# A change to a kernel

A Trainium2 kernel in raw Bass. Each change is traced through the code before it is run; then its result is given, and at the end why.

## The inputs

The reference program's inputs, by name, type and shape:

~~~text
x: float32 [1250, 1024]
src: int32 [40000]
dst: int32 [40000]
L0_gnn_W1: float32 [1024, 1500]
L0_gnn_b1: float32 [1500]
L0_gnn_W2: float32 [1500, 1024]
L0_gnn_b2: float32 [1024]
L0_ffn_W: float32 [1024, 1024]
L0_ffn_Wp: float32 [256, 1024]
L0_ffn_bp: float32 [256]
L0_ffn_sim: float32 [256, 4]
L0_ffn_temp: float32 [1]
L0_ffn_Wd0: float32 [1, 1024]
L0_ffn_Wu0: float32 [1024, 1]
L0_ffn_Wd1: float32 [2, 1024]
L0_ffn_Wu1: float32 [1024, 2]
L0_ffn_Wd2: float32 [4, 1024]
L0_ffn_Wu2: float32 [1024, 4]
L0_ffn_Wd3: float32 [8, 1024]
L0_ffn_Wu3: float32 [1024, 8]
~~~

## The kernel

This version passes the check below. Parts that the changes do not touch are left out, as marked.

~~~python
from contextlib import ExitStack
from math import sqrt
import numpy as np
import concourse.bass as bass
from concourse import mybir
ALU = mybir.AluOpType
ACT = mybir.ActivationFunctionType
F32 = mybir.dt.float32
F16 = mybir.dt.float16
I32 = mybir.dt.int32
AX_X = mybir.AxisListType.X
P = 128
N = 1250
D = 1024
MID = 1500
E = 40000
PROJ = 256
RANKS = (1, 2, 4, 8)
NEXP = len(RANKS)
R = sum(RANKS)
PD = PROJ + R
CLAMP_MAX = float(np.log(1.0 / 0.01))
NT = -(-N // P)
FT = D // P
MT = -(-MID // P)
W = 32
NWIN = NT * P // W
WPT = P // W
KEYS = NT * W
NCH = -(-E // P)
CG = -(-NCH // P)
CROWS = CG * P
DSPLIT = [(0, 417), (417, 417), (834, 416)]
MIDP = MT * P
HALF = MIDP // 2
GP = 96
X_SCALE = 1024.0
T1_SCALE = 8.0
KG = 4
KRING = 16
SRING = 32
SLOTS = MT + 1
def rows(t, n):
    return min(P, n - t * P)
def window_slots():
    out = []
    for w in range(NWIN):
        u0, u1 = (min(1.0, sqrt(v * W / N)) for v in (w, w + 1))
        p = u1 - u0
        out.append(int(E * p + 5 * sqrt(E * p * (1 - p)) + P - 2) // P + 1)
    return out
WSLOTS = window_slots()
WFIRST = [sum(WSLOTS[:w]) for w in range(NWIN + 1)]
NSLOT = WFIRST[NWIN]
assert NSLOT <= 512
NG = -(-NSLOT // KG)
NBLK = -(-NSLOT // P)
REST_WINS = [w for w in range(NWIN) if P * WSLOTS[w] + 1 > 2048]
REST_TILES = 1 + max(REST_WINS) // WPT
assert REST_WINS == list(range(WPT * REST_TILES))
FSLOT = 24
NF = -(-NSLOT // FSLOT)
AHEAD = 5
def feature_pieces(i):
    out, c, end = [], i * FSLOT, min((i + 1) * FSLOT, NSLOT)
    while c < end:
        n = min(end - c, P - c % P)
        out.append((c // P, c % P, n, (c - i * FSLOT) * P))
        c += n
    return out
DEG_AT, ROOT_AT, SCALE_AT, SOURCE_AT, LO_AT = ({NWIN: []} for _ in range(5))
for g in range(NT):
    w0 = WPT * g + WPT + 1
    for table, w in ((DEG_AT, w0), (ROOT_AT, w0 + 1), (SCALE_AT, max(w0 + 3, 18 + g // 3)),
                     (SOURCE_AT, max(w0 + 3, 19 + 2 * g)), (LO_AT, max(w0 + 5, 22 + 2 * g))):
        table.setdefault(min(w, NWIN), []).append(g)
SQ_A = 8
SQ_AT = {29 + i: (i,) for i in range(SQ_A)}
W1_AT = {f: range(3 * (f - 2), min(3 * (f - 1), 2 * FT)) for f in range(2, FT)}
W2_AT = {7: (0, 1, 2), 8: (3, 4, 5), 9: (6, 7, 8), 10: (9, 10), 11: (11,)}
def build(nc, x, src_rows, dst_rows, ranges, line, member, W1, b1, W2, b2, WT, WpdT, bp, simT, temp, WuT, out):
    with ExitStack() as ctx:
        def sb(name, shape, dt):
            return ctx.enter_context(nc.sbuf_tensor(name, shape, dt))
        def sem(name):
            return ctx.enter_context(nc.semaphore(name))
        adj = sb("adj", [P, NT, NT * P], F16)
        arena2 = sb("arena2", [P, 2 * NT * D + NT * NT * P], F16)
        arena3 = sb("arena3", [P, SLOTS * 2048], F16)
        arena4 = sb("arena4", [P, 2 * NT * D], F16)
        class Carve:
            def __init__(self, arena, size):
                self.arena, self.at, self.size = arena, 0, size
            def take(self, n, dt=F16):
                words = n * (2 if dt != F16 else 1)
                v = self.arena[:, self.at:self.at + words]
                self.at += words
                assert self.at <= self.size, (self.at, self.size)
                return v if dt == F16 else v.bitcast(dt)
        A2, A3, A4 = 2 * NT * D + NT * NT * P, SLOTS * 2048, 2 * NT * D
        c = Carve(arena2, A2)
        xs_hi = c.take(NT * D).rearrange("p (t f) -> p t f", t=NT)
        xs_lo = c.take(NT * D).rearrange("p (t f) -> p t f", t=NT)
        adj_rest = c.take(NT * NT * P).rearrange("p (t d) -> p t d", t=NT)
# ... lines 105 to 111 left out
        x_raw = c.take(NT * D, F32).rearrange("p (t f) -> p t f", t=NT)
# ... lines 113 to 175 left out
        def col(n):
            used_cols[0] += n
            assert used_cols[0] <= 176
            return cols[:, used_cols[0] - n:used_cols[0]]
        cmin, cmax, bcol, badc = col(CG), col(CG), col(2), col(2)
        xsum, xss, nmean, rstd = col(NT), col(NT), col(NT), col(NT)
        sdeg, isd, xscale, xbias = col(NT), col(NT), col(NT), col(NT)
# ... lines 183 to 187 left out
        def sm(n):
            used_small[0] += n
            assert used_small[0] <= 320
            return small[:, used_small[0] - n:used_small[0]]
# ... lines 192 to 197 left out
        stats, mv, lnr = sm(12), sm(2), sm(4)
        W1_, B1_, T1_, W2_, H_, PD_, WW_, WU_ = range(8)
        Z_, G_ = B1_, T1_
        C_H, C_P, C_B, C_L = range(4)
# ... lines 202 to 205 left out
        bank = [ctx.enter_context(nc.psum_tensor(f"bank{i}", [P, 512], F32)) for i in range(8)]
        rest_dram = nc.dram_tensor("adj_rest_dram", (P, NT * NT * P), F16, kind="Internal").ap()
        S = {}
        class Sems:
            def __getitem__(self, name):
                if name not in S:
                    S[name] = sem(name)
                return S[name]
        S_ = Sems()
        x_in = [sem(f"x_in{t}") for t in range(NT)]
# ... lines 216 to 220 left out
            def __init__(self, eng, s):
                self.eng, self.s, self.n = eng, S_[s], 0
            def __call__(self, ins):
                self.n += 1
                ins.then_inc(self.s, 1)
                self.eng.wait_ge(self.s, self.n)
# ... lines 227 to 239 left out
        def stage_freed(eng, i):
            if loads[i][0] == "sq":
                eng.wait_ge(S_["stage_sq"], squares[i + 1])
            else:
                eng.wait_ge(S_["stage_lo"], i + 1 - squares[i + 1])
        def places(a, k, c0):
            if a == "W1":
                v = arena3[:, :].rearrange("p (s h k n) -> p s h k n", s=SLOTS, h=2, k=FT)
                q = slice(1 + c0 // P, 1 + (c0 + HALF) // P)
                return v[:, q, 0, k, :], v[:, q, 1, k, :], W1_
            if a == "W2":
                return w2_slot[k][:, 0, :], w2_slot[k][:, 1, :], W2_
            if a == "Wpd":
                return wpd_hi[:, k, :], wpd_lo[:, k, :], PD_
            return w_hi[:, k, :], w_lo[:, k, :], WW_
        NCONST = 17
        block = ctx.enter_context(nc.Block())
        @block.sync
        def _(sp):
# ... lines 259 to 263 left out
            for t in range(NT):
                m = rows(t, N)
                sp.dma_start(x_raw[0:m, t, :], x[t * P:t * P + m, :]).then_inc(x_in[t], 16)
            for i, (kind, a, k, c0, n) in enumerate(loads):
                if i >= 2:
# ... lines 269 to 273 left out
        def _(gp):
# ... lines 275 to 289 left out
                gp.memset(o, v).then_inc(S_["consts"], 1)
            gp.wait_ge(S_["consts"], NCONST - 1)
            gp.memset(eps_c, 1e-5).then_inc(S_["consts"], 1)
            gp.dma_start(b1c, b1).then_inc(S_["b1_in"], 16)
            gp.memset(feat_rows, 1.0).then_inc(S_["feat_ones"], 1)
            gp.wait_ge(S_["feat_ones"], 1)
            rest_f32 = adj_rest.rearrange("p t d -> p (t d)").bitcast(F32)
            gp.memset(rest_f32, 0.0).then_inc(S_["rest_zero"], 1)
            gp.wait_ge(S_["flag_set"], 1)
            bad = gp.value_load(flag_i[0:1, 0:1], min_val=0, max_val=2 * NWIN)
            with gp.If(bad == 0):
                for i in range(NF):
                    if i >= 2:
                        gp.wait_ge(S_["score_made"], FSLOT // KG * (i - 1))
                    for b, r0, n, at in feature_pieces(i):
                        gp.wait_ge(S_["feat_out"], b + 1)
                        for k in range(3):
                            gp.dma_start(feat_rows[k:k + 1, i % 2, at:at + n * P], feat_blk[r0:r0 + n, b, k, :])\
                                .then_inc(feat_in[i % 2], 16)
                gp.wait_ge(S_["rest_made"], len(REST_WINS))
            with gp.Else():
                gp.wait_ge(S_["rest_made"], NWIN)
            gp.wait_ge(S_["rest_zero"], 1)
            gp.dma_start(rest_dram, adj_rest.rearrange("p t d -> p (t d)")).then_inc(S_["spilled"], 16)
            gp.wait_ge(S_["t1_lo"], 3 * FT)
            gp.dma_start(row_bc[:, 0:D], b2.partition_broadcast(P)).then_inc(S_["b2_in"], 16)
            gp.wait_ge(S_["z_mm"], NT)
            for t in range(NT):
                m = rows(t, N)
# ... lines 319 to 322 left out
            for t in range(NT):
                m = rows(t, N)
                gp.wait_ge(xr_in[t], 16)
                gp.tensor_tensor(x2[0:m, t, :], x2[0:m, t, :], row_bc[0:m, 0:D], ALU.add).then_inc(S_["x2_b"], 1)
            gp.wait_ge(S_["x2_b"], NT)
            gp.dma_start(sim_bc[:], simT.partition_broadcast(P)).then_inc(S_["sim_in"], 16)
# ... lines 329 to 343 left out
        def _(dve):
            V = nc.vector
# ... lines 346 to 361 left out
            V.tensor_tensor(feat[:, :, 0, :], sq_i, src_i, ALU.subtract)
            V.tensor_scalar(keys[:, 1], win_i, float(KEYS), None, ALU.mult).then_inc(S_["keys_ready"], 1)
            dve.wait_ge(S_["range_done"], 1)
            q = slice(0, NWIN)
# ... lines 366 to 385 left out
            def scale_source(g, link):
                dve.wait_ge(S_["sdeg_done"], g + 1)
                V.tensor_scalar(sdeg[:, g:g + 1], sdeg[:, g:g + 1], 1.0, None, ALU.max)
                link(V.tensor_scalar(degv[:, g:g + 1], degv[:, g:g + 1], 1.0, None, ALU.max))
                invert_root(sdeg[:, g:g + 1], degv[:, g:g + 1], isd[:, g:g + 1], ntmp, link)
                link(V.scalar_tensor_tensor(xscale[:, g:g + 1], isd[:, g:g + 1], X_SCALE, rstd2[:, g:g + 1],
                                            ALU.mult, ALU.mult))
                V.tensor_tensor(xbias[:, g:g + 1], xscale[:, g:g + 1], nmean[:, g:g + 1], ALU.mult)\
                    .then_inc(S_["isd_done"], 1)
            def source_lo(g):
                m = rows(g, N)
                dve.wait_ge(S_["xhi_made"], g + 1)
                V.tensor_tensor(xs_lo[0:m, g, :], x_raw[0:m, g, :], xs_hi[0:m, g, :], ALU.subtract)\
                    .then_inc(S_["xlo_made"], 1)
            def invert_root(root, square, out, tmp, link):
                link(V.reciprocal(out, root))
                link(V.tensor_tensor(tmp, out, out, ALU.mult))
                link(V.tensor_tensor(tmp, tmp, square, ALU.mult))
                link(V.tensor_scalar(tmp, tmp, -0.5, 1.5, ALU.mult, ALU.add))
                link(V.tensor_tensor(out, out, tmp, ALU.mult))
            def invert_std(link):
                dve.wait_ge(S_["x_std"], 1)
                link(V.tensor_scalar(xss, xss, 1.0 / D, 1e-5, ALU.mult, ALU.add))
                invert_root(rstd, xss, rstd2, xsum, link)
            def short_path():
                link = Link(dve, "link_fast")
                dve.wait_ge(S_["turned"], 1)
                V.tensor_copy(key_col[:, 0:NSLOT], bank[4][:, 0:NSLOT]).then_inc(S_["turned_used"], 1)
                dve.wait_ge(S_["turned_used"], 1)
                for w in range(NWIN):
                    for n in range(WFIRST[w], WFIRST[w + 1]):
                        if n % KG == 0 and n >= KRING:
                            dve.wait_ge(S_["key_used"], (n - KRING) // KG + 1)
                        ins = V.tensor_scalar(key_hot[:, n % KRING, :], iota16[:], float(KEYS * w),
                                              key_col[:, n:n + 1], ALU.add, ALU.is_equal)
                        if n % KG == KG - 1 or n == NSLOT - 1:
                            ins.then_inc(S_["key_made"], 1)
                    if w == 13:
                        invert_std(link)
                    for g in SCALE_AT.get(w, ()):
                        scale_source(g, link)
                    for g in LO_AT.get(w, ()):
                        source_lo(g)
                for g in SCALE_AT[NWIN]:
                    scale_source(g, link)
                    if g >= 1 and g - 1 in LO_AT[NWIN]:
                        source_lo(g - 1)
                source_lo(NT - 1)
            def long_path():
                link = Link(dve, "link_slow")
                for i, c in enumerate((key_col, src_col)):
                    dve.wait_ge(S_["turned"], i + 1)
                    V.tensor_copy(c[:, 0:CROWS], bank[4 + i][:, 0:CROWS]).then_inc(S_["turned_used"], 1)
                dve.wait_ge(S_["turned_used"], 2)
                with dve.Fori(0, NWIN) as w:
                    with dve.Fori(0, NCH) as c:
                        dve.wait_ge(S_["slow_used"], w * NCH + c + 1)
                        V.tensor_scalar(src_hot[:, 0, :], iota16[:, 0:P], src_col[:, bass.ds(c, 1)], None, ALU.is_equal)
                        V.tensor_scalar(key_hot[:, 0, :], iota16[:], win_key[:, bass.ds(w, 1)],
                                        key_col[:, bass.ds(c, 1)], ALU.add, ALU.is_equal)\
                            .then_inc(S_["slow_made"], 1)
                invert_std(link)
                for g in range(NT):
                    scale_source(g, link)
                for g in range(NT):
                    source_lo(g)
            bad = dve.value_load(flag_i[0:1, 0:1], min_val=0, max_val=2 * NWIN)
            with dve.If(bad == 0):
                short_path()
            with dve.Else():
                long_path()
            link(V.tensor_scalar(xss, sdeg, 45.0, None, ALU.is_gt))
            V.tensor_reduce(bigc[:, 0:1], xss, AX_X, ALU.max).then_inc(S_["big_col"], 1)
            for j in range(3):
                if j == 2:
# ... lines 461 to 468 left out
            def pow2(cs, link):
                link(V.tensor_scalar(bound[:, cs], bound[:, cs], 1e-30, None, ALU.max))
                link(V.tensor_scalar(ipw.bitcast(I32)[:, cs], bound.bitcast(I32)[:, cs], 0x7F800000, None,
                                     ALU.bitwise_and))
                link(V.tensor_scalar(pw.bitcast(I32)[:, cs], ipw.bitcast(I32)[:, cs], -1.0, float(268 << 23),
                                     ALU.mult, ALU.add))
                link(V.tensor_scalar(ipw.bitcast(I32)[:, cs], ipw.bitcast(I32)[:, cs], float(-(14 << 23)), None,
                                     ALU.add))
            def split_lo(i):
                kind, a, k, c0, n = loads[i]
                m = rows(k, nrows[a])
                dve.wait_ge(S_["stage_hi"], i + 1 - squares[i + 1])
                hi, lo, p = places(a, k, c0)
                src = stage[0:m, i % 2, 0:n]
                if a == "W1":
                    src = src.rearrange("p (s n) -> p s n", n=P)
                V.scalar_tensor_tensor(lo[0:m], src, pw[0:m, p:p + 1], hi[0:m], ALU.mult, ALU.subtract)\
                    .then_inc(S_["stage_lo"], 1)
            def norms_ready(n):
                dve.wait_ge(S_["norm_done"], n)
            def t1_val(i):
                f, (n0, n) = i // 3, DSPLIT[i % 3]
                if i % 3 == 0:
                    dve.wait_ge(S_["t1_mm"], f + 1)
                if i == 0:
                    dve.wait_ge(S_["bcast_used"], 3)
                if i >= 2:
                    dve.wait_ge(S_["t1_lo"], i - 1)
                V.tensor_tensor(val[:, i % 2, 0:n], bank[3 * (f % 2) + i % 3][:, 0:n], row_bc[:, n0:n0 + n], ALU.mult)\
                    .then_inc(S_["t1_val"], 1)
            def t1_lo(i):
                f, (n0, n) = i // 3, DSPLIT[i % 3]
                dve.wait_ge(S_["t1_hi"], i + 1)
                V.tensor_tensor(t1T[1][:, f, n0:n0 + n], val[:, i % 2, 0:n], t1T[0][:, f, n0:n0 + n], ALU.subtract)\
                    .then_inc(S_["t1_lo"], 1)
# ... lines 504 to 527 left out
            for mt in range(MT):
                m = rows(mt, MID)
                for j in range(3):
                    i, (n0, n) = 3 * mt + j, DSPLIT[j]
                    dve.wait_ge(S_["h_hi"], i + 1)
                    V.tensor_tensor(hT[1][0:m, mt, n0:n0 + n], val[0:m, i % 2, 0:n], hT[0][0:m, mt, n0:n0 + n],
                                    ALU.subtract).then_inc(S_["h_lo"], 1)
                if mt == 6:
                    norms_ready(3)
# ... lines 537 to 550 left out
            for t in range(NT):
                m = rows(t, N)
                for j in range(2):
                    i = 2 * t + j
                    dve.wait_ge(S_["z_hi"], i + 1)
                    V.tensor_tensor(z[1][0:m, t, j * 512:(j + 1) * 512], val[0:m, i % 2, :],
                                    z[0][0:m, t, j * 512:(j + 1) * 512], ALU.subtract).then_inc(S_["z_lo"], 1)
            norms_ready(5)
            link(V.tensor_copy(bound[:, PD_:WW_ + 1], norms[:, PD_:WW_ + 1]))
# ... lines 560 to 565 left out
            def x2_tile(t):
# ... lines 567 to 578 left out
                link(ins)
                V.bn_aggr(mv[0:m, :], stats[0:m, :].rearrange("p (a b) -> p a b", a=2)).then_inc(S_["ln_var"], 1)
                dve.wait_ge(S_["ln_std"], t + 1)
                link(V.tensor_scalar(mv[0:m, 1:2], mv[0:m, 1:2], 1e-5, None, ALU.add))
# ... lines 583 to 586 left out
            def yT_lo_tile(t):
                m = rows(t, N)
                for j in range(2):
                    dve.wait_ge(S_["yt_hi"], 2 * t + j + 1)
                    V.tensor_tensor(yT_lo[:, 4 * j:4 * j + 4, t * P:t * P + m],
                                    bank[6 + j][:, :].rearrange("p (k d) -> p k d", k=4)[:, :, 0:m],
                                    yT_hi[:, 4 * j:4 * j + 4, t * P:t * P + m], ALU.subtract)\
                        .then_inc(S_["yt_lo"], 1)
# ... lines 595 to 614 left out
            for t in range(NT):
# ... lines 616 to 620 left out
                V.scalar_tensor_tensor(pr[t % 2][0:m, :], b[0:m, 0:PROJ], coef[0:m, C_P:C_P + 1], bp_bc[0:m, :],
                                       ALU.mult, ALU.add).then_inc(S_["p_val"], 1)
                V.tensor_scalar(down[0:m, t, :], b[0:m, PROJ:PD], coef[0:m, C_P:C_P + 1], None, ALU.mult)\
                    .then_inc(S_["p_used"], 1)
# ... lines 625 to 634 left out
            def each(v):
                return v.unsqueeze(2).to_broadcast([P, NT, NEXP])
# ... lines 637 to 641 left out
            link(V.tensor_reduce(gmax, logit, AX_X, ALU.max))
            V.tensor_tensor(logit, logit, each(gmax), ALU.subtract).then_inc(S_["exp_in"], 1)
            dve.wait_ge(S_["exp_out"], 1)
            link(V.tensor_reduce(gsum, ex, AX_X, ALU.add))
# ... lines 646 to 663 left out
            link(V.tensor_copy(g_rows[:, :, 0:R], gated))
            V.tensor_tensor(g_rows[:, :, 64:64 + R], gated, g_rows[:, :, 0:R], ALU.subtract).then_inc(S_["g_made"], 1)
            norms_ready(6)
            link(V.tensor_copy(bound[:, WU_:WU_ + 1], norms[:, WU_:WU_ + 1]))
# ... lines 668 to 670 left out
            link(V.tensor_copy(wu[0:GP, :], wu_raw[0:GP, :]))
            V.tensor_tensor(wu[32:64, :], wu_raw[32:64, :], wu[32:64, :], ALU.subtract).then_inc(S_["wu_done"], 1)
            dve.wait_ge(S_["gt_mm"], 1)
            for j in range(2):
# ... lines 675 to 677 left out
            for t in range(NT):
# ... lines 679 to 683 left out
                for j in range(2):
                    V.scalar_tensor_tensor(res[t % 2][0:m, j * 512:(j + 1) * 512], bank[q + j][0:m, :],
                                           coef[0:m, C_B:C_B + 1], x2[0:m, t, j * 512:(j + 1) * 512],
                                           ALU.mult, ALU.add).then_inc(S_["res_half"], 1)
                dve.wait_ge(S_["res_half"], 2 * t + 2)
                for j in range(2):
# ... lines 690 to 694 left out
        def _(act):
            A = nc.scalar.activation
            link = Link(act, "link_a")
            last_note = [None]
            def note_free():
                if last_note[0]:
                    act.wait_ge(S_[last_note[0][0]], last_note[0][1])
            def noted(name, value):
                last_note[0] = (name, value)
            def x_stats(t, link):
                m = rows(t, N)
                act.wait_ge(x_in[t], 16)
                if t == 0:
                    act.wait_ge(S_["consts"], NCONST)
                link(A(junk[0:m, :], x_raw[0:m, t, :], ACT.Copy, accum_out=xsum[0:m, t:t + 1]))
                link(A(nmean[0:m, t:t + 1], xsum[0:m, t:t + 1], ACT.Copy, scale=-1.0 / D))
                link(A(junk[0:m, :], x_raw[0:m, t, :], ACT.Square, bias=nmean[0:m, t:t + 1],
                       accum_out=xss[0:m, t:t + 1]))
            def x_std():
                A(rstd, xss, ACT.Sqrt, bias=eps_c, scale=1.0 / D).then_inc(S_["x_std"], 1)
            def square(i):
                kind, a, k, c0, n = loads[i]
                m = rows(k, nrows[a])
                ss = {"W1": w1_ss, "W2": w2_ss, "W": w_ss, "Wpd": wpd_ss}[a]
                q = 2 * k + c0 // HALF if a == "W1" else k
                act.wait_ge(stage_in[i % 2], 16 * (i // 2 + 1))
                note_free()
                A(junk[0:m, 0:n], stage[0:m, i % 2, 0:n], ACT.Square, accum_out=ss[0:m, q:q + 1])\
                    .then_inc(S_["stage_sq"], 1)
                noted("stage_sq", squares[i + 1])
            def add_up(q, v):
                note_free()
                last_note[0] = None
                return A(junk[:, 0:v.shape[1]], v, ACT.Copy, accum_out=sums[:, q:q + 1])
            def norm(n, q0, q1):
                act.wait_ge(S_["norm_sum"], n)
                A(norms[:, q0:q1], bank[7][:, 0:q1 - q0], ACT.Sqrt).then_inc(S_["norm_done"], 1)
            def split_hi(i):
                kind, a, k, c0, n = loads[i]
                m = rows(k, nrows[a])
                act.wait_ge(stage_in[i % 2], 16 * (i // 2 + 1))
                hi, lo, p = places(a, k, c0)
                src = stage[0:m, i % 2, 0:n]
                if a == "W1":
                    src = src.rearrange("p (s n) -> p s n", n=P)
                A(hi[0:m], src, ACT.Copy, scale=pw[0:m, p:p + 1]).then_inc(S_["stage_hi"], 1)
            def degree_root(g):
                act.wait_ge(S_["deg_done"], g + 1)
                A(degv[:, g:g + 1], bank[7][:, g:g + 1], ACT.Copy)
                A(sdeg[:, g:g + 1], bank[7][:, g:g + 1], ACT.Sqrt).then_inc(S_["sdeg_done"], 1)
            def source(g, link):
                m = rows(g, N)
                act.wait_ge(S_["isd_done"], g + 1)
                link(A(x_raw[0:m, g, :], x_raw[0:m, g, :], ACT.Identity, bias=xbias[0:m, g:g + 1],
                       scale=xscale[0:m, g:g + 1]))
                A(xs_hi[0:m, g, :], x_raw[0:m, g, :], ACT.Copy).then_inc(S_["xhi_made"], 1)
            def take(w, j=None):
                act.wait_ge(S_["win_done"], w + 1)
                b = bank[w % WPT if j is None else j]
                A(adj[:, :, bass.ds(w * W, W)], b[:, 0:KEYS].rearrange("p (t d) -> p t d", t=NT), ACT.Copy)\
                    .then_inc(S_["adj_made"], 1)
            def take_rest(w, j=None):
                act.wait_ge(S_["sub_done"], w + 1)
                b = bank[w % WPT if j is None else j]
                A(adj_rest[:, :, bass.ds(w * W, W)], b[:, 0:KEYS].rearrange("p (t d) -> p t d", t=NT), ACT.Copy)\
                    .then_inc(S_["rest_made"], 1)
            act.wait_ge(S_["flag_set"], 1)
            bad = act.value_load(flag_i[0:1, 0:1], min_val=0, max_val=2 * NWIN)
            with act.If(bad == 0):
                flink = Link(act, "link_fast_a")
                def source_hots(g):
                    n = min(KG, NSLOT - KG * g)
                    if g * KG >= SRING:
                        act.wait_ge(S_["key_used"], g - SRING // KG + 1)
                    act.wait_ge(S_["score_made"], g + 1)
                    q = KG * g % SRING
                    A(src_hot[:, q:q + n, :].rearrange("p s n -> p (s n)"), bank[5 + g % 2][:, 0:n * P], ACT.Relu)\
                        .then_inc(S_["src_made"], 1)
                for b in range(NBLK):
                    m = rows(b, NSLOT)
                    act.wait_ge(S_["feat_mm"], b + 1)
                    A(feat_blk[0:m, b].rearrange("p k e -> p (k e)"), bank[b][0:m, 0:3 * P], ACT.Copy)\
                        .then_inc(S_["feat_out"], 1)
                for g in range(AHEAD):
                    source_hots(g)
                for w in range(NWIN):
                    for n in range(WFIRST[w], WFIRST[w + 1]):
                        if n % KG == 0 and n // KG + AHEAD < NG:
                            source_hots(n // KG + AHEAD)
                    take(w)
                    if w - 1 in REST_WINS:
                        act.wait_ge(S_["rest_zero"], 1)
                        take_rest(w - 1)
                    if w < NT:
                        x_stats(w, flink)
                    if w == NT:
                        x_std()
                    for i in SQ_AT.get(w, ()):
                        square(i)
                    for g in ROOT_AT.get(w, ()):
                        degree_root(g)
                    for g in SOURCE_AT.get(w, ()):
                        source(g, flink)
                for g in ROOT_AT[NWIN]:
                    degree_root(g)
                for g in SOURCE_AT[NWIN]:
                    source(g, flink)
                note_free()
            with act.Else():
                last_note[0] = None
                slink = Link(act, "link_slow_a")
                act.wait_ge(S_["rest_zero"], 1)
                with act.Fori(0, NT) as g:
                    for j in range(WPT):
                        take(WPT * g + j, j)
                        take_rest(WPT * g + j, j)
                for t in range(NT):
                    x_stats(t, slink)
                x_std()
                for i in range(SQ_A):
                    square(i)
                for g in range(NT):
                    degree_root(g)
                for g in range(NT):
                    source(g, slink)
                note_free()
            last_note[0] = None
            for j in range(3):
                act.wait_ge(S_["bcast_made"], j + 1)
                n = min(512, NT * P - 512 * j)
                A(row_bc[:, 512 * j:512 * j + n], bank[6 + j % 2][:, 0:n], ACT.Copy, scale=T1_SCALE / X_SCALE)\
                    .then_inc(S_["bcast_used"], 1)
            for i in range(SQ_A, 2 * FT):
                square(i)
            link(add_up(W1_, w1_ss))
# ... lines 830 to 855 left out
            for mt in range(MT):
# ... lines 857 to 861 left out
                for j in range(3):
# ... lines 863 to 865 left out
                    A(val[0:m, i % 2, 0:n], bank[3 * (mt % 2) + j][0:m, 0:n], ACT.Relu, bias=b1s[0:m, mt:mt + 1],
                      scale=coef[0:m, C_H:C_H + 1]).then_inc(S_["h_val"], 1)
                    act.wait_ge(S_["h_val"], i + 1)
                    A(hT[0][0:m, mt, n0:n0 + n], val[0:m, i % 2, 0:n], ACT.Copy).then_inc(S_["h_hi"], 1)
# ... lines 870 to 919 left out
            def yT_hi_tile(t):
                m = rows(t, N)
                for j in range(2):
                    act.wait_ge(S_["yt_mm"], 2 * t + j + 1)
                    A(yT_hi[:, 4 * j:4 * j + 4, t * P:t * P + m],
                      bank[6 + j][:, :].rearrange("p (k d) -> p k d", k=4)[:, :, 0:m], ACT.Copy)\
                        .then_inc(S_["yt_hi"], 1)
            npd = [i for i, l in enumerate(loads) if l[0] == "split" and l[1] == "Wpd"]
            for t in range(NT):
                m = rows(t, N)
                act.wait_ge(S_["ln_var"], t + 1)
                A(lnr[0:m, 0:1], mv[0:m, 1:2], ACT.Sqrt, bias=eps_c[0:m, :]).then_inc(S_["ln_std"], 1)
                act.wait_ge(S_["ln_coef"], t + 1)
                if t == 0:
# ... lines 934 to 936 left out
                A(val[0:m, :, :].rearrange("p a b -> p (a b)"), x2[0:m, t, :], ACT.Identity, bias=lnr[0:m, 3:4],
                  scale=lnr[0:m, 2:3]).then_inc(S_["y_made"], 1)
                if t >= 1:
                    yT_hi_tile(t - 1)
# ... lines 941 to 975 left out
        def _(pe):
            T = nc.tensor
# ... lines 978 to 991 left out
            def close_window(j, t):
                T.matmul(bank[j][:, bass.ds(t * W, W)], ident16[:], ident16[:, j * W:(j + 1) * W],
                         start=False, stop=True, skip_group_check=True).then_inc(S_["win_done"], 1)
            def open_window(j):
                T.matmul(bank[j][:, 0:W], ident16[:], zero16[:], start=True, stop=False, skip_group_check=True)
            def subtract(w, j):
                pe.wait_ge(S_["adj_made"], w + 1)
                T.matmul(bank[j][:, 0:KEYS], minus16[:], adj[:, :, bass.ds(w * W, W)], start=False, stop=True,
                         skip_group_check=True).then_inc(S_["sub_done"], 1)
            def degrees(g, parts):
                if len(parts) == 2:
                    pe.wait_ge(S_["rest_made"], WPT * (g + 1))
                else:
                    pe.wait_ge(S_["adj_made"], WPT * (g + 1))
                if g:
                    pe.wait_ge(S_["sdeg_done"], g)
                for i, a in enumerate(parts):
                    for t in range(NT):
                        ins = T.matmul(bank[7][:, g:g + 1], a[:, t, g * P:(g + 1) * P], ones16[:, 0:1],
                                       start=(i == 0 and t == 0), stop=(i == len(parts) - 1 and t == NT - 1))
                ins.then_inc(S_["deg_done"], 1)
            pe.wait_ge(S_["flag_set"], 1)
            bad = pe.value_load(flag_i[0:1, 0:1], min_val=0, max_val=2 * NWIN)
            with pe.If(bad == 0):
                def gather_features(b):
                    m = rows(b, NSLOT)
                    for j in range(CG):
                        ins = T.matmul(bank[b][0:m, 0:3 * P], pick_slot[:, j, b * P:b * P + m],
                                       feat[:, j].rearrange("p k e -> p (k e)"), start=(j == 0), stop=(j == CG - 1))
                    ins.then_inc(S_["feat_mm"], 1)
                feat_count = [0, 0]
                def scores(g):
                    i = KG * g // FSLOT
                    if KG * g % FSLOT == 0:
                        feat_count[i % 2] += 3 * len(feature_pieces(i))
                        pe.wait_ge(feat_in[i % 2], 16 * feat_count[i % 2])
                    if g >= 2:
                        pe.wait_ge(S_["src_made"], g - 1)
                    for c in range(KG * g, min(KG * g + KG, NSLOT)):
                        q = c % KG * P
                        f = (c - i * FSLOT) * P
                        ins = T.matmul(bank[5 + g % 2][:, q:q + P], feat_rows[:, i % 2, f:f + P], line16[:],
                                       start=True, stop=True)
                    ins.then_inc(S_["score_made"], 1)
# ... lines 1036 to 1049 left out
                for w in range(NWIN):
                    j = w % WPT
                    if w >= WPT:
                        pe.wait_ge(S_["adj_made"], w - WPT + 1)
                        if w - WPT in REST_WINS:
                            pe.wait_ge(S_["rest_made"], w - WPT + 1)
                    for n in range(WFIRST[w], WFIRST[w + 1]):
                        if n % KG == 0:
                            if n // KG + AHEAD < NG:
                                scores(n // KG + AHEAD)
                            pe.wait_ge(S_["src_made"], n // KG + 1)
                            pe.wait_ge(S_["key_made"], n // KG + 1)
                        ins = T.matmul(bank[j][:, 0:KEYS], src_hot[:, n % SRING, :], key_hot[:, n % KRING, :],
                                       start=(n == WFIRST[w]), stop=False, skip_group_check=True)
                        if n % KG == KG - 1:
                            ins.then_inc(S_["key_used"], 1)
                    close_window(j, w // WPT)
                    if w - 1 in REST_WINS:
                        subtract(w - 1, (w - 1) % WPT)
                    for g in DEG_AT.get(w, ()):
                        degrees(g, (adj, adj_rest) if g < REST_TILES else (adj,))
                for g in DEG_AT[NWIN]:
                    degrees(g, (adj,))
                pe.wait_ge(S_["rest_zero"], 1)
                pe.wait_ge(S_["adj_made"], NWIN)
                pe.wait_ge(S_["rest_made"], len(REST_WINS))
            with pe.Else():
                pe.wait_ge(S_["keys_ready"], 1)
# ... lines 1078 to 1085 left out
                def slow_windows(g):
                    for j in range(WPT):
                        w = WPT * g + j
                        open_window(j)
                        with pe.Fori(0, NCH) as c:
                            pe.wait_ge(S_["slow_made"], w * NCH + c + 1)
                            T.matmul(bank[j][:, 0:KEYS], src_hot[:, 0, :], key_hot[:, 0, :], start=False, stop=True,
                                     skip_group_check=True).then_inc(S_["slow_used"], 1)
                        close_window(j, g)
                        subtract(w, j)
                slow_windows(0)
                with pe.Fori(1, NT) as g:
                    pe.wait_ge(S_["rest_made"], WPT * g)
                    slow_windows(g)
                for g in range(NT):
                    degrees(g, (adj, adj_rest))
                pe.wait_ge(S_["rest_made"], NWIN)
            def norm_mm(n, q0, q1):
                pe.wait_ge(S_["norm_in"], n)
                if n == 1:
                    pe.wait_ge(S_["bcast_used"], 3)
                else:
                    pe.wait_ge(S_["norm_done"], n - 1)
                T.matmul(bank[7][:, 0:q1 - q0], ones[:], sums[:, q0:q1], start=True, stop=True)\
                    .then_inc(S_["norm_sum"], 1)
            def t1_group(f, t, last=False):
                m = rows(t, N)
                for p, xp in enumerate((xs_hi, xs_lo)):
                    for j, (n0, n) in enumerate(DSPLIT):
                        ins = T.matmul(bank[3 * (f % 2) + j][:, 0:n], xp[0:m, t, f * P:(f + 1) * P],
                                       adj[0:m, t, n0:n0 + n], start=(t == 0 and p == 0), stop=(last and p == 1),
                                       skip_group_check=True)
                return ins
            def t1_rest(f):
                with pe.If(big > 0):
                    for t in range(NT):
                        m = rows(t, N)
                        for xp in (xs_hi, xs_lo):
                            for j, (n0, n) in enumerate(DSPLIT):
                                T.matmul(bank[3 * (f % 2) + j][:, 0:n], xp[0:m, t, f * P:(f + 1) * P],
                                         adj_rest[0:m, t, n0:n0 + n], start=False, stop=False, skip_group_check=True)
            big = None
            for f in range(FT):
                if f >= 2:
                    pe.wait_ge(S_["t1_val"], 3 * (f - 1))
                for t in range(NT):
                    if f == 0:
                        pe.wait_ge(S_["xlo_made"], t + 1)
                    if t == NT - 1:
                        if f == 0:
# ... lines 1136 to 1173 left out
            for t in range(NT):
# ... lines 1175 to 1179 left out
                for k in range(MT):
                    K = rows(k, MID)
# ... lines 1182 to 1193 left out
            def turn(t):
                m = rows(t, N)
                pe.wait_ge(S_["y_made"], t + 1)
                for j in range(2):
                    if t >= 1:
                        pe.wait_ge(S_["yt_lo"], 2 * (t - 1) + j + 1)
                    for i in range(4):
                        k = 4 * j + i
                        ins = T.transpose(bank[6 + j][:, i * P:i * P + m], val[0:m, k // 4, i * P:(i + 1) * P],
                                          ident[0:m, 0:m])
                    ins.then_inc(S_["yt_mm"], 1)
            def conv2(t, s, a, first, last):
                m, K = rows(t, N), rows(s, N)
                for p in range(2):
                    for j in range(2):
                        ins = T.matmul(bank[2 * (t % 3) + j][0:m, :], a[0:K, s, t * P:t * P + m],
                                       z[p][0:K, s, j * 512:(j + 1) * 512], start=(first and p == 0),
                                       stop=(last and p == 1), skip_group_check=True)
                return ins
            pe.wait_ge(S_["norm_done"], 5)
            for t in range(NT):
                if t < 3:
                    pe.wait_ge(S_["z_val"], 2 * (NT - 2 + min(t, 2)) if t else 2 * NT - 4)
                else:
                    pe.wait_ge(S_["x2_done"], t - 2)
# ... lines 1219 to 1230 left out
            def project(t):
                m = rows(t, N)
                b = bank[(t + 2) % 6]
                pe.wait_ge(S_["x2_done"], min(NT, 8 + t // 2))
                if t >= 6:
                    pe.wait_ge(S_["p_used"], t - 5)
                pe.wait_ge(S_["yt_lo"], 2 * t + 2)
                for k in range(FT):
                    for q, (yp, wp) in enumerate(((yT_hi, wpd_hi), (yT_hi, wpd_lo), (yT_lo, wpd_hi))):
                        ins = T.matmul(b[0:m, 0:PD], yp[:, k, t * P:t * P + m], wp[:, k, :],
                                       start=(k == 0 and q == 0), stop=(k == FT - 1 and q == 2))
                ins.then_inc(S_["p_mm"], 1)
# ... lines 1243 to 1276 left out
def square_line():
    l = np.arange(P)
    out = np.zeros((P, P), np.float16)
    out[0], out[1], out[2], out[3], out[4] = -1, -1, 2 * l, -(l * l // 16 * 16), 1 - l * l % 16
    return out
def slot_members():
    out = np.zeros((NWIN + 1, NSLOT), np.float16)
    for w in range(NWIN):
        out[w, WFIRST[w]:WFIRST[w + 1]] = 1
        out[NWIN, WFIRST[w]:WFIRST[w + 1]] = np.arange(WSLOTS[w])
    return out
def kernel(**inputs):
# ... lines 1289 to 1311 left out
    args = [nc.dram_tensor("in_" + k, v.shape, mybir.dt.from_np(v.dtype), kind="ExternalInput").ap()
            for k, v in arrays.items()]
    o = nc.dram_tensor("out", (N, D), F32, kind="ExternalOutput").ap()
# ... lines 1315 to 1318 left out
~~~

## The check

Each version is built for the chip and then run in the instruction-level simulator with its race detector on. The run must end, and the outputs must be finite and agree with the reference within bounds. A version can fail by a data race, a semaphore race, a deadlock, NaN or inf, wrong values, a read of memory that it has not written, or a refusal by the build. The simulator fills memory that was never written with NaN and refuses most reads of bytes that still belong to an earlier tile. The race detector takes semaphore waits and drains, with what follows from them, as order. Queue order serves between TensorE's matmuls and transposes, except in the row-tile case below; on another engine it does not order a compute instruction's write after an earlier compute instruction's read, whatever the distance. It also counts as data races, when nothing orders them, two engines on one PSUM bank and 32-partition quadrant, reads included; two matmuls from different row tiles of one tiling mode into one bank and quadrant; and two Pool instructions in which different Q7 cores both read or both write the same 16 partitions, the cores being counted from each operand's start partition. A wait on an engine's compute instruction covers its earlier compute instructions. Most reads of SBUF or PSUM bytes last written under another tensor's name are refused, padding included.

## Change 1, to the kernel above

~~~diff
--- before.py
+++ after.py
@@ -68,14 +68,26 @@
         out.append((c // P, c % P, n, (c - i * FSLOT) * P))
         c += n
     return out
-DEG_AT, ROOT_AT, SCALE_AT, SOURCE_AT, LO_AT = ({NWIN: []} for _ in range(5))
-for g in range(NT):
-    w0 = WPT * g + WPT + 1
-    for table, w in ((DEG_AT, w0), (ROOT_AT, w0 + 1), (SCALE_AT, max(w0 + 3, 18 + g // 3)),
-                     (SOURCE_AT, max(w0 + 3, 19 + 2 * g)), (LO_AT, max(w0 + 5, 22 + 2 * g))):
-        table.setdefault(min(w, NWIN), []).append(g)
-SQ_A = 8
-SQ_AT = {29 + i: (i,) for i in range(SQ_A)}
+def by_group(pairs):
+    out = {NG: []}
+    for group, item in pairs:
+        out.setdefault(min(group, NG), []).append(item)
+    return out
+def tile_ends(tiles, later):
+    return [(WFIRST[WPT * g + WPT + (g < REST_TILES)] // KG + later, g) for g in tiles]
+ACT_STATS = 7
+STATS_AT = by_group((2 + 2 * t, t) for t in range(ACT_STATS))
+BN_AT = by_group((6 + 4 * (t - ACT_STATS), t) for t in range(ACT_STATS, NT))
+STD_AT, INVERT_AT = 20, 23
+DEG_AT = by_group(tile_ends(range(NT), 3))
+ROOT_AT = by_group(tile_ends(range(NT), 4))
+SCALE_AT = by_group(tile_ends(range(NT), 9))
+HI_AT = by_group(tile_ends(range(NT), 8))
+LO_AT = {}
+for group, g in tile_ends(range(NT), 10):
+    LO_AT.setdefault(min(NF - 1, group // (FSLOT // KG) + 1), []).append(g)
+SQ_A = 4
+SQ_AT = by_group((70 + 8 * i, i) for i in range(SQ_A))
 W1_AT = {f: range(3 * (f - 2), min(3 * (f - 1), 2 * FT)) for f in range(2, FT)}
 W2_AT = {7: (0, 1, 2), 8: (3, 4, 5), 9: (6, 7, 8), 10: (9, 10), 11: (11,)}
 def build(nc, x, src_rows, dst_rows, ranges, line, member, W1, b1, W2, b2, WT, WpdT, bp, simT, temp, WuT, out):
@@ -293,6 +305,11 @@
             gp.dma_start(b1c, b1).then_inc(S_["b1_in"], 16)
             gp.memset(feat_rows, 1.0).then_inc(S_["feat_ones"], 1)
             gp.wait_ge(S_["feat_ones"], 1)
+            def source_lo(g):
+                m = rows(g, N)
+                gp.wait_ge(S_["xhi_made"], g + 1)
+                gp.tensor_tensor(xs_lo[0:m, g, :], x_raw[0:m, g, :], xs_hi[0:m, g, :], ALU.subtract)\
+                    .then_inc(S_["xlo_made"], 1)
             rest_f32 = adj_rest.rearrange("p t d -> p (t d)").bitcast(F32)
             gp.memset(rest_f32, 0.0).then_inc(S_["rest_zero"], 1)
             gp.wait_ge(S_["flag_set"], 1)
@@ -306,9 +323,13 @@
                         for k in range(3):
                             gp.dma_start(feat_rows[k:k + 1, i % 2, at:at + n * P], feat_blk[r0:r0 + n, b, k, :])\
                                 .then_inc(feat_in[i % 2], 16)
+                    for g in LO_AT.get(i, ()):
+                        source_lo(g)
                 gp.wait_ge(S_["rest_made"], len(REST_WINS))
             with gp.Else():
                 gp.wait_ge(S_["rest_made"], NWIN)
+                for g in range(NT):
+                    source_lo(g)
             gp.wait_ge(S_["rest_zero"], 1)
             gp.dma_start(rest_dram, adj_rest.rearrange("p t d -> p (t d)")).then_inc(S_["spilled"], 16)
             gp.wait_ge(S_["t1_lo"], 3 * FT)
@@ -390,19 +411,25 @@
                 invert_root(sdeg[:, g:g + 1], degv[:, g:g + 1], isd[:, g:g + 1], ntmp, link)
                 link(V.scalar_tensor_tensor(xscale[:, g:g + 1], isd[:, g:g + 1], X_SCALE, rstd2[:, g:g + 1],
                                             ALU.mult, ALU.mult))
-                V.tensor_tensor(xbias[:, g:g + 1], xscale[:, g:g + 1], nmean[:, g:g + 1], ALU.mult)\
-                    .then_inc(S_["isd_done"], 1)
-            def source_lo(g):
+                link(V.tensor_tensor(xbias[:, g:g + 1], xscale[:, g:g + 1], nmean[:, g:g + 1], ALU.mult))
                 m = rows(g, N)
-                dve.wait_ge(S_["xhi_made"], g + 1)
-                V.tensor_tensor(xs_lo[0:m, g, :], x_raw[0:m, g, :], xs_hi[0:m, g, :], ALU.subtract)\
-                    .then_inc(S_["xlo_made"], 1)
+                V.tensor_scalar(x_raw[0:m, g, :], x_raw[0:m, g, :], xscale[0:m, g:g + 1], xbias[0:m, g:g + 1],
+                                ALU.mult, ALU.add).then_inc(S_["xval_made"], 1)
             def invert_root(root, square, out, tmp, link):
                 link(V.reciprocal(out, root))
                 link(V.tensor_tensor(tmp, out, out, ALU.mult))
                 link(V.tensor_tensor(tmp, tmp, square, ALU.mult))
                 link(V.tensor_scalar(tmp, tmp, -0.5, 1.5, ALU.mult, ALU.add))
                 link(V.tensor_tensor(out, out, tmp, ALU.mult))
+            def x_stats(t, link):
+                m = rows(t, N)
+                dve.wait_ge(x_in[t], 16)
+                for j in range(2):
+                    ins = V.bn_stats(stats[0:m, 6 * j:6 * j + 6], x_raw[0:m, t, j * 512:(j + 1) * 512])
+                link(ins)
+                link(V.bn_aggr(mv[0:m, :], stats[0:m, :].rearrange("p (a b) -> p a b", a=2)))
+                V.tensor_scalar(nmean[0:m, t:t + 1], mv[0:m, 0:1], -1.0, None, ALU.mult)
+                V.tensor_scalar(xss[0:m, t:t + 1], mv[0:m, 1:2], float(D), None, ALU.mult).then_inc(S_["bn_made"], 1)
             def invert_std(link):
                 dve.wait_ge(S_["x_std"], 1)
                 link(V.tensor_scalar(xss, xss, 1.0 / D, 1e-5, ALU.mult, ALU.add))
@@ -414,23 +441,21 @@
                 dve.wait_ge(S_["turned_used"], 1)
                 for w in range(NWIN):
                     for n in range(WFIRST[w], WFIRST[w + 1]):
+                        if n % KG == 0:
+                            for t in BN_AT.get(n // KG, ()):
+                                x_stats(t, link)
+                            if n // KG == INVERT_AT:
+                                invert_std(link)
+                            for g in SCALE_AT.get(n // KG, ()):
+                                scale_source(g, link)
                         if n % KG == 0 and n >= KRING:
                             dve.wait_ge(S_["key_used"], (n - KRING) // KG + 1)
                         ins = V.tensor_scalar(key_hot[:, n % KRING, :], iota16[:], float(KEYS * w),
                                               key_col[:, n:n + 1], ALU.add, ALU.is_equal)
                         if n % KG == KG - 1 or n == NSLOT - 1:
                             ins.then_inc(S_["key_made"], 1)
-                    if w == 13:
-                        invert_std(link)
-                    for g in SCALE_AT.get(w, ()):
-                        scale_source(g, link)
-                    for g in LO_AT.get(w, ()):
-                        source_lo(g)
-                for g in SCALE_AT[NWIN]:
+                for g in SCALE_AT[NG]:
                     scale_source(g, link)
-                    if g >= 1 and g - 1 in LO_AT[NWIN]:
-                        source_lo(g - 1)
-                source_lo(NT - 1)
             def long_path():
                 link = Link(dve, "link_slow")
                 for i, c in enumerate((key_col, src_col)):
@@ -444,11 +469,11 @@
                         V.tensor_scalar(key_hot[:, 0, :], iota16[:], win_key[:, bass.ds(w, 1)],
                                         key_col[:, bass.ds(c, 1)], ALU.add, ALU.is_equal)\
                             .then_inc(S_["slow_made"], 1)
+                for t in range(ACT_STATS, NT):
+                    x_stats(t, link)
                 invert_std(link)
                 for g in range(NT):
                     scale_source(g, link)
-                for g in range(NT):
-                    source_lo(g)
             bad = dve.value_load(flag_i[0:1, 0:1], min_val=0, max_val=2 * NWIN)
             with dve.If(bad == 0):
                 short_path()
@@ -711,6 +736,7 @@
                 link(A(junk[0:m, :], x_raw[0:m, t, :], ACT.Square, bias=nmean[0:m, t:t + 1],
                        accum_out=xss[0:m, t:t + 1]))
             def x_std():
+                act.wait_ge(S_["bn_made"], NT - ACT_STATS)
                 A(rstd, xss, ACT.Sqrt, bias=eps_c, scale=1.0 / D).then_inc(S_["x_std"], 1)
             def square(i):
                 kind, a, k, c0, n = loads[i]
@@ -742,11 +768,9 @@
                 act.wait_ge(S_["deg_done"], g + 1)
                 A(degv[:, g:g + 1], bank[7][:, g:g + 1], ACT.Copy)
                 A(sdeg[:, g:g + 1], bank[7][:, g:g + 1], ACT.Sqrt).then_inc(S_["sdeg_done"], 1)
-            def source(g, link):
+            def source_hi(g):
                 m = rows(g, N)
-                act.wait_ge(S_["isd_done"], g + 1)
-                link(A(x_raw[0:m, g, :], x_raw[0:m, g, :], ACT.Identity, bias=xbias[0:m, g:g + 1],
-                       scale=xscale[0:m, g:g + 1]))
+                act.wait_ge(S_["xval_made"], g + 1)
                 A(xs_hi[0:m, g, :], x_raw[0:m, g, :], ACT.Copy).then_inc(S_["xhi_made"], 1)
             def take(w, j=None):
                 act.wait_ge(S_["win_done"], w + 1)
@@ -779,26 +803,28 @@
                     source_hots(g)
                 for w in range(NWIN):
                     for n in range(WFIRST[w], WFIRST[w + 1]):
-                        if n % KG == 0 and n // KG + AHEAD < NG:
-                            source_hots(n // KG + AHEAD)
+                        if n % KG == 0:
+                            g = n // KG
+                            if g + AHEAD < NG:
+                                source_hots(g + AHEAD)
+                            for t in STATS_AT.get(g, ()):
+                                x_stats(t, flink)
+                            if g == STD_AT:
+                                x_std()
+                            for t in ROOT_AT.get(g, ()):
+                                degree_root(t)
+                            for t in HI_AT.get(g, ()):
+                                source_hi(t)
+                            for i in SQ_AT.get(g, ()):
+                                square(i)
                     take(w)
                     if w - 1 in REST_WINS:
                         act.wait_ge(S_["rest_zero"], 1)
                         take_rest(w - 1)
-                    if w < NT:
-                        x_stats(w, flink)
-                    if w == NT:
-                        x_std()
-                    for i in SQ_AT.get(w, ()):
-                        square(i)
-                    for g in ROOT_AT.get(w, ()):
-                        degree_root(g)
-                    for g in SOURCE_AT.get(w, ()):
-                        source(g, flink)
-                for g in ROOT_AT[NWIN]:
-                    degree_root(g)
-                for g in SOURCE_AT[NWIN]:
-                    source(g, flink)
+                for t in ROOT_AT[NG]:
+                    degree_root(t)
+                for t in HI_AT[NG]:
+                    source_hi(t)
                 note_free()
             with act.Else():
                 last_note[0] = None
@@ -808,7 +834,7 @@
                     for j in range(WPT):
                         take(WPT * g + j, j)
                         take_rest(WPT * g + j, j)
-                for t in range(NT):
+                for t in range(ACT_STATS):
                     x_stats(t, slink)
                 x_std()
                 for i in range(SQ_A):
@@ -816,7 +842,7 @@
                 for g in range(NT):
                     degree_root(g)
                 for g in range(NT):
-                    source(g, slink)
+                    source_hi(g)
                 note_free()
             last_note[0] = None
             for j in range(3):
@@ -1057,6 +1083,8 @@
                         if n % KG == 0:
                             if n // KG + AHEAD < NG:
                                 scores(n // KG + AHEAD)
+                            for g in DEG_AT.get(n // KG, ()):
+                                degrees(g, (adj, adj_rest) if g < REST_TILES else (adj,))
                             pe.wait_ge(S_["src_made"], n // KG + 1)
                             pe.wait_ge(S_["key_made"], n // KG + 1)
                         ins = T.matmul(bank[j][:, 0:KEYS], src_hot[:, n % SRING, :], key_hot[:, n % KRING, :],
@@ -1066,9 +1094,7 @@
                     close_window(j, w // WPT)
                     if w - 1 in REST_WINS:
                         subtract(w - 1, (w - 1) % WPT)
-                    for g in DEG_AT.get(w, ()):
-                        degrees(g, (adj, adj_rest) if g < REST_TILES else (adj,))
-                for g in DEG_AT[NWIN]:
+                for g in DEG_AT[NG]:
                     degrees(g, (adj,))
                 pe.wait_ge(S_["rest_zero"], 1)
                 pe.wait_ge(S_["adj_made"], NWIN)
~~~

### Trace

1. The diff, hunk by hunk.
- Tables: window keys become key-group keys through `by_group` and `tile_ends`. `ACT_STATS = 7`, `SQ_A` goes from 8 to 4, `SOURCE_AT` is replaced by `HI_AT`, and `LO_AT` is keyed by feature chunk.
- Pool: gains `source_lo` (reads `x_raw`, `xs_hi`; writes `xs_lo`; waits `xhi_made`; increments `xlo_made`) in both branches.
- Vector: `scale_source` now scales `x_raw` in place and increments `xval_made`. A new `x_stats` for tiles 7 to 9 uses `stats`, `mv`, `nmean`, `xss` and `bn_made`. `source_lo` leaves this engine.
- Scalar: `x_std` waits `bn_made`; `source` becomes `source_hi`, waiting `xval_made`; its jobs are placed by group; statistics cover tiles 0 to 6.
- TensorE: `degrees` (bank 7) moves inside the slot loop.

2. Numbers. NT=10, NWIN=40, WPT=4. `window_slots` gives 54, 24, 19, 16, 15, 14, 13, 12 and so on. WFIRST at 5, 8, 12, 16, 20, 24, 28, 32, 36, 40 is 128, 167, 209, 246, 280, 312, 341, 369, 397, 418. NSLOT=418, NG=105, NF=18; `REST_WINS` is 0..3 and REST_TILES=1, as the assertion requires. Tile ends in groups, call them G: 32, 41, 52, 61, 70, 78, 85, 92, 99, 104. DEG is G+3, ROOT G+4, HI G+8, SCALE G+9, clipped to 105. All ten tiles occur once in each table; the `[NG]` entries are drained after the loops in rising order.

3. Does HI before SCALE deadlock? Tile 0: Scalar at group 40 waits `xval_made` 1, which Vector produces at group 41, before that group's `key_used` wait. Vector's last earlier wait is group 40's: (160-16)//4+1 = 37, so TensorE must finish groups 0..36. Group 36 needs `src_made` 37, sent by Scalar at its group 31; `scores(41)` there needs `src_made` 40, sent at Scalar group 34. `scale_source(0)` needs `sdeg_done` 1, at Scalar group 36, after `degrees(0)` at TensorE group 35. In general Vector at G+9 needs TensorE only through G+4, whose source tiles Scalar issued by G+2. No cycle forms.

4. Can `degrees` run that early? `degrees(0)` waits `rest_made` 4. `take_rest(3)` follows `take(4)`, after slot 127, between Scalar groups 31 and 32; TensorE issues `subtract(3, 3)` after closing window 4, also before group 32. Group 35 is later. A middle trip, tile 4: window 19 ends at slot 279, and `degrees(4)` at group 73 waits `adj_made` 20, taken by Scalar after slot 279. The last, tile 9, follows all windows. Up to tile 7, Scalar's ROOT at G+4 first needs scores issued by TensorE at G+4, after `degrees` at G+3; at tile 8 (group 103) no scores are left to issue. Closed.

5. Does `degrees` in an open window disturb its sum? Windows use banks 0..3, scores 5 and 6, degrees bank 7. The Trainium skill's PSUM page limits a starting matmul's bit clearing to its own bank and quadrants, so the open window keeps its bits. Against Scalar's reads of bank 7, `pe.wait_ge(S_["sdeg_done"], g)` remains; that root follows the `degv` copy, so both reads are covered.

6. Statistics on Vector. Tiles 7, 8, 9 run at groups 6, 10, 14. Each waits its own `x_in[t]`. The second `bn_stats` is linked, covering the first; `bn_aggr` is linked before `mv` is read. Does the next tile's `bn_aggr` overwrite `mv` while unlinked `nmean` and `xss` operations still read it? The next `link(ins)` waits on a later Vector instruction and so covers both. Variance times D is the centred square sum that Scalar made; `nmean` is minus the mean. Meaning is kept.

7. `x_std` sits at Scalar group 20 and waits `bn_made` 3, from Vector group 14, which needs `key_used` 10 for group 13. Scalar's last statistics are at group 14. Vector's `invert_std` is at group 23; its last earlier key wait is group 22's, `key_used` 19, while Scalar group 20 needs `scores(25)` at TensorE group 20. That needs `key_made` 20, already sent. First SCALE is 41, so `rstd2` exists. `invert_std` rewrites `xss` and `xsum` after `x_std`, covering Scalar's reads. Columns 7..9 of `xsum` are now never written by Scalar, but here it is scratch: `tmp` is written before being read.

8. Could Vector's writes to `nmean` and `xss` race with initial memsets of these columns? Scalar waits `consts` at t == 0; Vector has no printed wait of that kind. The list of Pool memsets (lines 275 to 289) and Vector's opening (346 to 361) are left out, so who initialises these columns and whether `turned` already orders it cannot be read. This stays a residual risk, not a finding.

9. In-place scaling. `xbias` is now linked before use as a pointer scalar, which the Trainium skill's Vector page demands for same-engine read-after-write. Both scalars are F32 `[m, 1]`. Input and output coincide exactly. Earlier Scalar reads of `x_raw` are ordered by the `x_std` wait; Vector's own `bn_stats` reads by links. Scalar then waits `xval_made`, and Pool waits `xhi_made`, inheriting the Vector write.

10. Pool chunks: (G+10)//6+1 capped at 17 gives 8, 9, 11, 12, 14, 15, 16, 17, 17, 17. Does a blocked `source_lo` starve features? At chunk 8, groups to 53 are issued before blocking on tile 0, whose HI needs scores to group 45. Tile 1: chunk 9 reaches 59, HI at 49 needs 54. Tile 6: chunk 16 reaches 101, HI at 93 needs 98. Tiles 7..9 wait behind the last chunk. Closed. The spill comes later, but no printed producer of `xhi_made` waits for it.

11. Pool operand legality: all three are in SBUF and start at partition 0, so each core keeps its own 16 partitions; `xs_lo` is apart from `adj_rest` in the carve. TensorE waits `xlo_made` t+1 before reading. Later Vector writes into reused memory go through `t1_mm`, after all ten `xlo_made`, so Pool's `x_raw` reads are covered there. Some carving lines are left out.

12. Squares: 0..3 at groups 70, 78, 86, 94; then `range(SQ_A, 2 * FT)` starts at 4, so none is lost. `junk` is safe: statistics end linked at group 14, each square calls `note_free()`, and the branch ends with `note_free()`.

13. The long path: Vector runs statistics 7..9 before `invert_std`; Scalar runs 0..6, then waits `bn_made`. Pool waits `rest_made` 40, then takes tiles in order. Counts match the short path.

14. No fault follows from the printed lines. The riskiest new access is Pool's read of `x_raw` after the in-place write on Vector; `gp.wait_ge(S_["xhi_made"], g + 1)`, behind Scalar's `xval_made` wait, closes it. The remaining doubt is the initialisation in step 8. The forecast is a pass.

Verdict before the run: it passes the check (chance of passing: 82 in 100).

### Result

The version passed the check.

## Why change 1 passed

A near version deadlocked:

~~~text
DeadlockException: Deadlock detected!
simulate(): machine quiescent with 54 timeline(s) still parked — deadlock:
  core 0 I-2741: parked on SemWait { wait: SyncWait { sync_type: semaphore, id: 221, ant_name: Some("win_done"), wait_mode: sem_ge_imm, wait_value: Some(5), wait_reg: None }, receive_overhead_ns: 8 }
  core 0 I-330: parked on SemWait { wait: SyncWait { sync_type: semaphore, id: 140, ant_name: Some("xhi_made"), wait_mode: sem_ge_imm, wait_value: Some(1), wait_reg: None }, receive_overhead_ns: 35 }
[cut]
~~~

From that version to this one:

~~~diff
--- before.py
+++ after.py
@@ -75,5 +75,5 @@
     return out
 def tile_ends(tiles, later):
-    return [(WFIRST[WPT * g + WPT] // KG + later, g) for g in tiles]
+    return [(WFIRST[WPT * g + WPT + (g < REST_TILES)] // KG + later, g) for g in tiles]
 ACT_STATS = 7
 STATS_AT = by_group((2 + 2 * t, t) for t in range(ACT_STATS))
~~~

The easiest place to break was `degrees(0)`, moved inside TensorE's slot loop. It has two parts, so it waits `rest_made` for `WPT * (g + 1)` = 4. The fourth increment is `take_rest(3)`, which Scalar runs after `take(4)`; that waits `win_done` 5, sent when TensorE closes window 4.

`WFIRST[5]` is 128, so with `(g < REST_TILES)` tile 0 ends at group 128//4 = 32 and `degrees(0)` falls at group 35, after window 4 and `subtract(3, 3)`.

The near version used `WFIRST[4]` = 113: 113//4 + 3 = 31. Group 31 starts at slot 124, still inside window 4 (slots 113 to 127). TensorE waits there for `rest_made` 4 before it can close window 4, while Scalar waits `win_done` 5: a cycle. The message shows I-2741 on `win_done` 5, matching `take(4)`, and I-330 on `xhi_made` 1, likely Pool's `source_lo(0)` as a victim. TensorE's own park is in the cut part, so it is likely.

The rule, in-order waits on one queue against a producer behind them, follows from the code. In the earlier kernel `w0 = WPT * g + WPT + 1` gave window 5, after `close_window`.

The trace in hindsight. The forecast was right. Step 4 decided it: `degrees(0)` needs `rest_made` 4, which comes between Scalar groups 31 and 32, and the call is at group 35. Step 2 had used `WFIRST[5]` for tile 0, though no step named the `(g < REST_TILES)` term or what its absence would do. Steps 8 and 11 rested on left-out lines: the initialisation of `nmean` and `xss`, part of the carving, and where `t1_mm` is incremented. The pass settles those doubts for the simulated check. The line that differs feeds only tables used in the `bad == 0` branches, so the near version's deadlock shows that the check reached that path; whether an input also took the other path is not printed, so step 13's count for it may be not run; the chip is not run either.

To carry over. When a wait moves from the end of a window into the loop over its slot groups, compute the group it lands in and check that the awaited increment needs no later instruction of the same queue; here the remainder pass runs one window late, which shifts tile 0's end by one window.
